# A change to a kernel

A Trainium2 kernel in raw Bass. Each change is traced through the code before it is run; then its result is given, and at the end why.

## The inputs

From the reference program:

~~~python
kernel_name = 'mk_perceiver_d1_seqx_r4_20a85d'
~~~

The reference program's inputs, by name, type and shape:

~~~text
x: float32 [8, 64, 256]
ctx_768: float32 [8, 1601, 192]
mask_BxS2_bk0: bool [8, 1601]
L0_xattn_ln_x_g: float32 [192]
L0_xattn_ln_x_b: float32 [192]
L0_xattn_ln_l_g: float32 [256]
L0_xattn_ln_l_b: float32 [256]
L0_xattn_qn_g: float32 [64]
L0_xattn_kn_g: float32 [64]
L0_xattn_Wq: float32 [256, 256]
L0_xattn_Wkv: float32 [512, 192]
L0_xattn_Wlkv: float32 [512, 256]
L0_xattn_Wo: float32 [256, 256]
L0_xattn_bo: float32 [256]
L0_attn_mu0: float32 [256]
L0_attn_W_x0: float32 [160, 256]
L0_attn_W_x2: float32 [256, 160]
L0_attn_x_bias: float32 [5, 256]
L0_attn_W_r: float32 [128, 256]
L0_attn_W_w1: float32 [64, 256]
L0_attn_W_w2: float32 [128, 64]
L0_attn_b_w2: float32 [128]
L0_attn_W_k: float32 [128, 256]
L0_attn_W_v: float32 [256, 256]
L0_attn_W_g: float32 [256, 256]
L0_attn_bonus: float32 [4, 32]
L0_attn_gn_weight: float32 [256]
L0_attn_gn_bias: float32 [256]
L0_attn_W_o: float32 [256, 256]
L0_ffn_gate_w: float32 [16, 256]
L0_ffn_e_bias: float32 [16]
L0_ffn_gate_proj: float32 [16, 128, 256]
L0_ffn_up_proj: float32 [16, 128, 256]
L0_ffn_down_proj: float32 [16, 256, 128]
L0_ffn_shared_gate_w: float32 [128, 256]
L0_ffn_shared_up_w: float32 [128, 256]
L0_ffn_shared_down_w: float32 [256, 128]
~~~

## The kernel

This version passes the check below. Parts that the changes do not touch are left out, as marked.

~~~python
from contextlib import ExitStack
import numpy as np
import concourse.bass as bass
from concourse import mybir
F32 = mybir.dt.float32
F32R = mybir.dt.float32r
BF16 = mybir.dt.bfloat16
U8 = mybir.dt.uint8
I32 = mybir.dt.int32
ALU = mybir.AluOpType
ACT = mybir.ActivationFunctionType
AX = mybir.AxisListType
P = 128
B, T, D = 8, 64, 256
S, DC = 1601, 192
H, DH = 4, 64
NT = B * T // P
# ... lines 18 to 22 left out
ROW = DC + 1
# ... lines 24 to 27 left out
NG = (FULL + 1) // 2 + 1
NPAIR = H // 2
NE, INTER, TOPK, TOPG, NGRP = 16, 128, 4, 2, 4
LEVELS = 6
TAKEN, NEVER = -2.0 ** 127, 2.0 ** 127
LN_EPS = 1e-5
# ... lines 34 to 55 left out
def build(nc, a, out):
    x_dram = a["x"].rearrange("b t d -> (b t) d").rearrange("(i p) d -> p i d", p=P)
    out_dram = out.rearrange("b t d -> (b t) d").rearrange("(i p) d -> p i d", p=P)
    with ExitStack() as ctx:
        def sb(name, shape, dt=F32):
            return ctx.enter_context(nc.sbuf_tensor(name, shape, dt))
        def sem(name):
            return ctx.enter_context(nc.semaphore(name))
        bank = ctx.enter_context(nc.psum_tensor("bank", [P, 8, 512], F32))
        ps = [bank[:, i, :] for i in range(8)]
        y_bank, misc = ps[6], ps[7]
        arena = sb("arena", [P, ARENA])
        def carve(at, *shapes, of=arena):
            views = []
            for shape in shapes:
                n = int(np.prod(shape[1:]))
                v = of[0:shape[0], at:at + n]
                if len(shape) == 3:
                    v = v.rearrange("p (a b) -> p a b", a=shape[1])
                if len(shape) == 4:
                    v = v.rearrange("p (a b c) -> p a b c", a=shape[1], b=shape[2])
                views.append(v)
                at += n
            assert at <= ARENA, at
            return (*views, at)
# ... lines 81 to 88 left out
        gu_part = [[split_a[:, 2 * i + part] for part in range(2)] for i in range(2)]
        down_part = [[split_a[:, 4 + i, part] for part in range(2)] for i in range(2)]
        x_part = [split_b[:, 2 * part:2 * part + 2] for part in range(2)]
        inter_part = [split_b[:, 4 + part] for part in range(2)]
        best = sb("best", [P, NT, 8])
        gbefore = sb("gbefore", [P, 16])
# ... lines 95 to 100 stand in the diff
        cols = sb("cols", [P, 23])
        lnl_g, lnl_b, mu0, bonus, qg, kg = (cols[:, i:j] for i, j in ((0, 2), (2, 4), (4, 6), (6, 7), (7, 8), (8, 9)))
        xbias = cols[:, 9:19].rearrange("p (c i) -> p c i", c=2)
        gnw, gnb = cols[:, 19:21], cols[:, 21:23]
        qkg = sb("qkg", [P, 1])
        wo = sb("wo", [P, 2, D])
# ... lines 107 to 121 left out
        X = sb("X", [P, NT, D])
        big = sb("big", [P, NT, D])
        st = sb("st", [P, NT, 6])
        mv = sb("mv", [P, NT, 2])
        rs = sb("rs", [P, NT])
# ... lines 127 to 131 left out
        *ctxT, at = carve(0, *[(P, 2, MROW)] * 2)
        xh0, xh1, at = carve(at, *[(P, FULL + 1, ROW)] * 2)
        *ksq, at = carve(at, *[(P, 2, D)] * 2)
        at_temp = 13056
        assert at <= at_temp
        xh2, xh3, at = carve(at_temp, *[(P, FULL + 1, ROW)] * 2)
# ... lines 138 to 144 stand in the diff
        cmv = sb("cmv", [P, 2, FULL + 1, 2])
        cve = sb("cve", [P, 2, FULL + 1])
        crs = sb("crs", [P, 2, FULL + 1])
        csd = sb("csd", [P, FULL + 1])
        sdT = sb("sdT", [FULL + 1, P])
        side_low = sb("side_low", [SMALL, 2, 256], F32R)
# ... lines 151 to 158 left out
        ysb, olat, yT, diag, mbc, row_max_part, _ = carve(0, (P, NPAIR, ROW), (P, NPAIR, P), (P, 2, NPAIR, P), (P, NPAIR, P), (P, D), (P, D), of=side)
        wt, xpb, fe, _ = carve(0, (65, B * T), (32, B * T), (P, 12, NT, NE), of=side)
        experts, at = carve(0, (P, NE + 1, 3 * 2 * INTER))
        ed = experts[:, :, 4 * INTER:]
        delta, at = carve(at, (P, 2, B * T))
        at_mixed = at
        *mixed, at_tmix = carve(at, *[(P, 2, B * T)] * 5)
        aT, _ = carve(at_mixed, (P, NT, H, P))
        sil0, sil1, inter0, inter1, at_pw = carve(at_mixed, *[(P, B * T)] * 4)
        sil, inter = [sil0, sil1], [inter0, inter1]
        *tmix, at = carve(at_tmix, *[(P, B * T)] * 2)
        on, _ = carve(at_tmix - 2 * 2 * B * T, (P, NT, D))
        rblk1, _ = carve(at_tmix, (P, H, NT, P // 2))
        xpa, rT, rkT, ew, vn, sgT, ex, ruk, rblk0, at = carve(
            at, (P, B * T), (P, B * T), (P, B * T), (P, NT, 128), (P, NT, D), (P, 2, B * T), (P, LEVELS, B * T), (P, B * T), (P, H, NT, P // 2))
        rhead = [wkv[:], big[:].rearrange("p i d -> p (i d)").rearrange("p (h k) -> p h k", h=2)]
        rblk = [rblk0, rblk1]
        acc = ex[:, 0:2, :].rearrange("p a (i d) -> p (a i) d", d=D)
        vd = delta.rearrange("p c k -> p (c k)").rearrange("p (i d) -> p i d", d=D)
        wv_mean = sb("wv_mean", [P, 2, 2 * H])
        dcoef = sb("dcoef", [P, NT, 4])
        hs = sb("hs", [P, 4, NT * H])
        fg = sb("fg", [P, 8, NT, NGRP])
        gw = sb("gw", [P, 3, NT, 16])
# ... lines 183 to 189 stand in the diff
        wkT_mm = sem("wkT_mm"); wkT_evac = sem("wkT_evac")
        lat_mm = sem("lat_mm"); vlat_mm = sem("vlat_mm"); vlat_evac = sem("vlat_evac")
        lat_sq = sem("lat_sq"); lat_ss = sem("lat_ss"); lat_r = sem("lat_r"); lat_n = sem("lat_n")
        lat_nT = sem("lat_nT"); lat_nT_evac = sem("lat_nT_evac"); lat_kT_evac = sem("lat_kT_evac")
        fold_mm = sem("fold_mm"); fold_high = sem("fold_high"); fold_low = sem("fold_low")
        refold_mm = sem("refold_mm"); refold_high = sem("refold_high"); refold_low = sem("refold_low"); key_twin = sem("key_twin")
        cstat = sem("cstat"); caggr = sem("caggr"); ctx_ready = sem("ctx_ready")
        sdT_mm = sem("sdT_mm"); sdT_evac = sem("sdT_evac")
        sd_rest = sem("sd_rest"); xs_split = sem("xs_split"); xs_rest = sem("xs_rest"); xs_early = sem("xs_early"); xs_small = sem("xs_small"); xs_side = sem("xs_side"); side_in = [sem(f"side_in{i}") for i in range(3)]
        k_mm = sem("k_mm"); k_sq = sem("k_sq"); k_ss = sem("k_ss"); k_r = sem("k_r"); s_norm = sem("s_norm"); s_max = sem("s_max")
        ls_mm = sem("ls_mm"); ls_evac = sem("ls_evac")
        max_ready = sem("max_ready"); maxT_mm = sem("maxT_mm"); max_diag = sem("max_diag"); mbc_mm = sem("mbc_mm"); mbc_evac = sem("mbc_evac")
        shifted = sem("shifted"); exp_done = sem("exp_done")
        y_part = sem("y_part"); y_mm = sem("y_mm"); y_evac = sem("y_evac"); olat_mm = sem("olat_mm"); olat_evac = sem("olat_evac")
        yT_mm = sem("yT_mm"); yT_evac = sem("yT_evac"); o_mm = sem("o_mm"); o_evac = sem("o_evac")
        res_mm = sem("res_mm"); res_add = sem("res_add")
        d_ready = sem("d_ready"); xx_ready = sem("xx_ready"); xp_mm = sem("xp_mm"); xp_act = sem("xp_act")
        wx2_zero = sem("wx2_zero"); wx2_in = sem("wx2_in"); mu_mm = sem("mu_mm"); mu_use = sem("mu_use"); mixed_even = sem("mixed_even"); mixed_odd = sem("mixed_odd")
        r_mm = sem("r_mm"); r_evac = sem("r_evac"); kk_mm = sem("kk_mm"); kk_evac = sem("kk_evac")
        w1_mm = sem("w1_mm"); w1_act = sem("w1_act"); w2_mm = sem("w2_mm"); w2_act = sem("w2_act")
        v_mm = sem("v_mm"); v_evac = sem("v_evac"); g_mm = sem("g_mm"); g_act = sem("g_act")
        e_mm = sem("e_mm"); e_act = sem("e_act"); ruk_ready = sem("ruk_ready"); dc_mm = sem("dc_mm")
        wv_centred = sem("wv_centred"); r_block = sem("r_block"); dc_evac = sem("dc_evac"); vd_ready = sem("vd_ready"); a_zero = sem("a_zero"); left_ready = sem("left_ready"); right_ready = sem("right_ready"); a_mm = sem("a_mm"); a_pick = sem("a_pick")
        av_mm = sem("av_mm"); o_sq = sem("o_sq")
        gn_var = sem("gn_var"); gn_r = sem("gn_r"); o_gated = sem("o_gated"); oT2_mm = sem("oT2_mm"); oT2_evac = sem("oT2_evac"); oT2_ready = sem("oT2_ready")
        gu_high = sem("gu_high"); gu_low = sem("gu_low"); ed_high = sem("ed_high"); ed_low = sem("ed_low")
        x_high = sem("x_high"); x_low = sem("x_low"); inter_high = sem("inter_high"); inter_low = sem("inter_low")
        gate_mm = sem("gate_mm"); gate_exp = sem("gate_exp"); comb_ready = sem("comb_ready")
        gu_mm = sem("gu_mm"); silu = sem("silu"); inter_ready = sem("inter_ready"); down_mm = sem("down_mm"); acc_done = sem("acc_done")
        pool_tick = sem("pool_tick"); vec_tick = sem("vec_tick")
# ... lines 220 to 240 left out
            return sn[(b // 2) % 2][lat_rows(b), FULL + 1, :]
        def key_banks(n):
            return (2, 4, 0)[n % 3]
        FOLD_BANK = (4, 5, 2, 3)
        def spare_bank(b):
# ... lines 246 to 252 stand in the diff
            return sn[1][:, 2 * i:2 * i + 2, :].rearrange("p a d -> p (a d)")
        @block.sync
        def _(sp):
            def load_context(b, part):
                full = a["ctx_768"][b, 0:FULL * P, :].rearrange("(p t) d -> p t d", t=FULL)
# ... lines 258 to 261 left out
            def load_turned(b, c):
# ... lines 263 to 268 left out
                if c == 1:
                    if b == 0:
                        sp.wait_ge(mask_ready, 1)
# ... lines 272 to 284 left out
            sp.dma_start(X[:], x_dram).then_inc(x_in, 16)
            for c in range(2):
                sp.dma_start(wkv_raw[0:CH[c], c, :], a["t_Wkv"][c * P:c * P + CH[c], :]).then_inc(setup_in, 16)
# ... lines 288 to 290 left out
            sp.dma_start(wq[:], a["t_Wq"].rearrange("(c p) n -> p c n", p=P)).then_inc(lat_in, 16)
            sp.dma_start(wlkv[:], a["t_Wlkv"].rearrange("(c p) n -> p c n", p=P)).then_inc(lat_in, 16)
            sp.wait_ge(pool_const, 1)
# ... lines 294 to 350 left out
            for i in range(NT):
                sp.wait_ge(acc_done, NE * NT + i + 1)
                sp.dma_start(out_dram[:, i, :], acc[:, i, :]).then_inc(stored, 16)
# ... lines 354 to 357 left out
        EXPERT = 3 * 16
        @block.gpsimd
        def _(pool):
            tick = [0]
            def then(ins):
                tick[0] += 1
# ... lines 364 to 370 stand in the diff
            for i in (0, 1):
                then(pool.memset(xh[i][:, :, DC:DC + 1], 1.0))
            pool.memset(qb[:], 0.0).then_inc(pool_const, 1)
            pool.wait_ge(pool_const, 1)
            def rstd(n):
                lo, hi = NORMS[n]
                pool.wait_ge(ln_aggr, n + 1)
                then(pool.tensor_scalar(rs[:, lo:hi], mv[:, lo:hi, 1], LN_EPS, None, ALU.add))
                pool.tensor_tensor(rs[:, lo:hi], rs[:, lo:hi], neg_half[:, 0:hi - lo], ALU.pow).then_inc(ln_rstd, 1)
            def context_scales(b):
                pool.wait_ge(caggr, 2 * b + 2)
                k = b % 2
                then(pool.tensor_scalar(cve[:, k], cmv[:, k, :, 1], LN_EPS, None, ALU.add))
                then(pool.tensor_tensor(crs[:, k], cve[:, k], neg_half[:, 0:FULL + 1], ALU.pow))
                if b:
                    pool.wait_ge(sdT_mm, b)
                pool.tensor_tensor(csd[:], cve[:, k], crs[:, k], ALU.mult).then_inc(ctx_ready, 2)
            def mask_bias():
                pool.wait_ge(mask_in_sem, 16)
                pool.tensor_scalar(mask_flat[:], mask_in[:], 1.0, -MASKED, ALU.subtract, ALU.mult).then_inc(mask_ready, 1)
            def latent_rms(half):
                pool.wait_ge(lat_ss, 4 * (half + 1))
                of_half = lambda v: v[:].rearrange("p (j x) -> p j x", j=2)[:, :, 2 * H * half:2 * H * (half + 1)]
                then(pool.tensor_scalar(of_half(qkr), of_half(qkss), 1.0 / DH, 1e-16, ALU.mult, ALU.max))
                pool.tensor_tensor(of_half(qkr), of_half(qkr), neg_half[:, 0:4 * H].rearrange("p (j x) -> p j x", j=2), ALU.pow).then_inc(lat_r, 1)
# ... lines 396 to 404 left out
                    pool.wait_ge(side_in[(n - 2) % 3], 32 * ((n - 2) // 3 + 1))
                pool.tensor_tensor(side_low[:, n % 2, 0:k], raw[0:SMALL, 1], v[0:SMALL, 2, 0:k].bitcast(F32), ALU.subtract).then_inc(xs_side, 1)
            def sd_low(b):
                pool.wait_ge(sdT_evac, b + 1)
                pool.tensor_tensor(sd_part[:, 1, :], sdT[:], sd_part[:, 0, :].bitcast(F32), ALU.subtract).then_inc(sd_rest, 1)
            def key_scales(n):
# ... lines 411 to 419 stand in the diff
            latent_rms(1)
            sd_low(0)
            split_rest(0)
            split_rest(1)
            for u in range(groups):
                b, g = divmod(u, NG)
# ... lines 426 to 431 left out
                key_scales(u)
                if u == 0:
                    pool.wait_ge(fold_mm, 4)
                    pool.wait_ge(vlat_mm, 2)
                    pool.wait_ge(lat_nT, 4)
                    for i in (2, 3):
# ... lines 438 to 447 stand in the diff
                pool.tensor_tensor(mixed[i][:, 1, :], tmix[1][:], xT[:, 1, :], ALU.add).then_inc(mixed_odd, 1)
                pool.wait_ge(mixed_odd, k + 1)
                if k == 3:
                    pool.wait_ge(r_mm, 1)
                    pool.wait_ge(w1_mm, 1)
# ... lines 453 to 456 left out
            pool.tensor_tensor(vd.rearrange("p i (h d) -> p (i h) d", h=H), vn.rearrange("p i (h d) -> p (i h) d", h=H),
                               dcoef[:].rearrange("p i h -> p (i h)").unsqueeze(2).broadcast_to([P, NT * H, DH]), ALU.mult).then_inc(vd_ready, 1)
            def gate_up_low(e):
                pool.wait_ge(gu_high, e + 1)
                pool.tensor_tensor(gu_part[e % 2][1].rearrange("p a b -> p (a b)"), experts[:, e, 0:512], gu_part[e % 2][0].rearrange("p a b -> p (a b)").bitcast(F32), ALU.subtract).then_inc(gu_low, 1)
            def down_low(e):
                pool.wait_ge(ed_high, e + 1)
                pool.tensor_tensor(down_part[e % 2][1], ed[:, e, :], down_part[e % 2][0].bitcast(F32), ALU.subtract).then_inc(ed_low, 1)
            for h in range(2):
                pool.wait_ge(gn_var, h + 1)
                part = slice(2 * H * h, 2 * H * (h + 1))
# ... lines 468 to 476 stand in the diff
                    gate_up_low(e + 2)
                if e + 1 < NE + 1:
                    down_low(e + 1)
        @block.tensor
        def _(pe):
            def mm(out_, l, r, start=True, stop=True, shared=False):
                return nc.tensor.matmul(out_, l, r, start=start, stop=stop, skip_group_check=shared)
            def keep_warm(to, n):
                for _ in range(n):
                    mm(to[:, 0:2 * P], ident[:], wo[:, 0, :])
            LATENT_BANK = (2, 3, 6, 7)
            def weight_sums():
                pe.wait_ge(pool_const, 1)
                pe.wait_ge(wkv_scaled, 1)
                for c in range(2):
                    mm(ps[4][:], ones[0:CH[c], :], wkv[0:CH[c], c, :], c == 0, c == 1)
                for c in range(2):
# ... lines 494 to 500 stand in the diff
                last.then_inc(tok_T, 1)
            def latent_queries(i):
                pe.wait_ge(tok_T_evac, 2)
                pe.wait_ge(lat_in, LATENT)
                to = ps[LATENT_BANK[i]]
                for c in range(2):
                    mm(to[:, 0:D], xT[:, c, i * P:(i + 1) * P], wq[:, c, :], c == 0, c == 1)
                for c in range(2):
                    last = mm(to[:, D:2 * D], xT[:, c, i * P:(i + 1) * P], wlkv[:, c, 0:D], c == 0, c == 1)
                last.then_inc(lat_mm, 1)
            def latent_values(k):
                for i in (2 * k, 2 * k + 1):
                    for c in range(2):
                        last = mm(ps[k][:, (i % 2) * D:(i % 2 + 1) * D], xT[:, c, i * P:(i + 1) * P], wlkv[:, c, D:2 * D], c == 0, c == 1)
                last.then_inc(vlat_mm, 1)
            def turn_queries():
                pe.wait_ge(lat_n, 2)
                for j in range(2):
                    for pair in range(NPAIR):
                        for i in range(NT):
                            last = nc.tensor.transpose(ps[LATENT_BANK[2 * j + pair]][:, i * P:(i + 1) * P], qk[:, j, i, pair * P:(pair + 1) * P], ident[:])
# ... lines 522 to 529 left out
            def turn_sd(b):
# ... lines 531 to 535 left out
                to = misc if b else ps[5]
# ... lines 537 to 544 left out
            def refold_queries(b):
# ... lines 546 to 549 left out
                for c in range(2):
                    for pair in range(NPAIR):
                        last = mm(misc[0:TWIN[c], (2 * c + pair) * P:(2 * c + pair + 1) * P], wkT[:, pair, c * P:c * P + TWIN[c]], qb[:, b * NPAIR + pair, :])
# ... lines 553 to 584 left out
            def turn_max(b):
# ... lines 586 to 594 left out
                for pair in range(NPAIR):
                    last = nc.tensor.transpose(misc[:, pair * P:(pair + 1) * P], row_max_part[:, pair * P:(pair + 1) * P], ident[:])
                last.then_inc(maxT_mm, 1)
            def spread_max(b):
                pe.wait_ge(max_diag, b + 1)
                mm(misc[:, 0:D], ones[:], diag[:].rearrange("p j k -> p (j k)")).then_inc(mbc_mm, 1)
            def context_sum(m):
# ... lines 602 to 611 left out
                if g == NG - 1:
                    for pair in range(NPAIR):
                        last = mm(y_bank[:, pair * D + ROW:pair * D + ROW + 1], lat_tile(b)[:, pair * P:(pair + 1) * P], ones[lat_rows(b), 0:1],
                                  False, pair == NPAIR - 1, shared=True)
                    last.then_inc(y_mm, 1)
            def latent_out(b):
# ... lines 618 to 623 left out
                for pair in range(NPAIR):
                    last = mm(misc[:, pair * P:(pair + 1) * P], lat_tile(b)[:, pair * P:(pair + 1) * P], vlat[lat_rows(b), b // 2, pair * P:(pair + 1) * P])
                last.then_inc(olat_mm, 1)
            def turn_sum(b):
# ... lines 628 to 631 left out
                for c in range(2):
                    for pair in range(NPAIR):
                        last = nc.tensor.transpose(misc[0:HEIGHT[c], (2 * c + pair) * P:(2 * c + pair + 1) * P], ysb[:, pair, c * P:c * P + HEIGHT[c]], ident[:])
                last.then_inc(yT_mm, 1)
            def head_out(b):
                pe.wait_ge(yT_evac, 2 * (b + 1))
                for pair in range(NPAIR):
                    to = misc[:, pair * P:(pair + 1) * P]
# ... lines 640 to 644 left out
            def project(i, to):
                pe.wait_ge(o_evac, 4 * (i + 1) if i else 8)
                if i == 0:
                    pe.wait_ge(mixer_in, MIXER)
                for c in range(NPAIR):
                    mm(to, oT[:, c, i * P:(i + 1) * P], wo[:, c, :], c == 0, False)
                last = mm(to, ones_row, bo[:], False, True)
# ... lines 652 to 658 stand in the diff
                last.then_inc(tok_T, 1)
            def first_rates(half):
                part = slice(half * 2 * P, (half + 1) * 2 * P)
                pe.wait_ge(xx_ready, 2 * (half + 1))
                for c in range(2):
                    mm(ps[2 * half][:, 0:2 * P], wx0[:, c, 0:P], mixed[0][:, c, part], c == 0, c == 1)
# ... lines 665 to 670 stand in the diff
                latent_queries(i)
            turn_key_weights()
            latent_values(0)
            latent_values(1)
            turn_sd(0)
            turn_queries()
            fold_queries()
            for u in range(steps):
# ... lines 679 to 685 left out
                if g == 0 and b == 6:
                    project(0, misc[:, 0:D])
                    project(1, misc[:, D:2 * D])
# ... lines 689 to 704 left out
                if g == 4 and b == 7:
                    pe.wait_ge(olat_evac, 6)
                    turn_tokens(0, misc)
# ... lines 708 to 890 left out
        def _(act):
# ... lines 892 to 900 left out
            def evac_values(k):
                act.wait_ge(vlat_mm, k + 1)
                A(vlat[:, 2 * k:2 * k + 2, :].rearrange("p i d -> p (i d)"), ps[k][:], ACT.Copy).then_inc(vlat_evac, 1)
            def evac_queries():
                act.wait_ge(qkg_ready, 1)
                for pair in range(NPAIR):
                    act.wait_ge(lat_nT, pair + 1)
                    for h in range(2):
                        part = slice(h * DH, (h + 1) * DH)
                        last = A(qb[part, pair::NPAIR, h * T:(h + 1) * T], ps[2 + pair][part, :].rearrange("p (b t) -> p b t", b=B), ACT.Copy,
                                 scale=qkg[part, 0:1])
                last.then_inc(lat_nT_evac, 1)
            def fold_high_part(j):
                pair, c = divmod(j, 2)
                act.wait_ge(fold_mm, j + 1)
                A(keyq[0:TWIN[c], 2 * c, 1:5, pair * P:(pair + 1) * P], ps[FOLD_BANK[j]][0:TWIN[c], :].rearrange("p (b q) -> p b q", b=4), ACT.Copy).then_inc(fold_high, 1)
            def refold_high_part(b):
                act.wait_ge(refold_mm, b - 3)
                for c in range(2):
                    last = A(keyq[0:TWIN[c], 2 * c, b % 4 + 1, :], misc[0:TWIN[c], 2 * c * P:2 * (c + 1) * P], ACT.Copy)
                last.then_inc(refold_high, 1)
            def twin(lo, hi):
                for j in range(2):
                    last = A(keyq[96:P, 2 + j, lo:hi, :], keyq[32 * j:32 * j + 32, 2, lo:hi, :].bitcast(F32), ACT.Copy)
                last.then_inc(key_twin, 1)
            def evac_sd(b):
# ... lines 927 to 929 left out
                A(sd_part[:, 0, :], (misc if b else ps[5])[0:FULL + 1, 0:P], ACT.Copy)
                A(sdT[:], (misc if b else ps[5])[0:FULL + 1, 0:P], ACT.Copy).then_inc(sdT_evac, 1)
            def split_high(n):
# ... lines 933 to 940 left out
                A(xs[n % 3][:, 0, 0:k], ctxT[b % 2][:, 0, 256 * g:256 * g + k], ACT.Copy).then_inc(xs_split, 1)
            def split_small(n):
# ... lines 943 to 946 left out
                A(xs[n % 3][0:96, 2:4, 0:k], ctxT[b % 2][0:96, 1:2, 256 * g:256 * g + k].broadcast_to([96, 2, k]), ACT.Copy).then_inc(xs_small, 1)
            def scale_context(n):
# ... lines 949 to 953 left out
                for t in tiles(g):
                    A(xh[b % 4][0:rows(t), t, 0:DC], xh[b % 4][0:rows(t), t, 0:DC], ACT.Copy, scale=crs[0:rows(t), b % 2, t:t + 1])
# ... lines 956 to 970 left out
            def evac_max(b):
# ... lines 972 to 974 left out
                A(mbc[:], misc[:, 0:D], ACT.Copy).then_inc(mbc_evac, 1)
            def evac_latent_scores(b):
# ... lines 977 to 980 left out
                A(lat_tile(b), spare_bank(b)[lat_rows(b), 0:D], ACT.Copy, scale=DH ** -0.5).then_inc(ls_evac, 1)
            def evac_turned_sum(b):
                act.wait_ge(yT_mm, b + 1)
                for c in range(2):
                    A(yT[0:HEIGHT[c], c, :, :], misc[0:HEIGHT[c], 2 * c * P:2 * (c + 1) * P].rearrange("p (j q) -> p j q", j=NPAIR), ACT.Copy).then_inc(yT_evac, 1)
            def evac_heads(b):
                act.wait_ge(o_mm, b + 1)
                for h in range(2):
                    part = slice(h * DH, (h + 1) * DH)
                    A(oT[part, :, b * T:(b + 1) * T], misc[part, 0:2 * P].rearrange("p (j k) -> p j k", j=NPAIR)[:, :, h * T:(h + 1) * T], ACT.Copy).then_inc(o_evac, 1)
            def evac_tokens(k, bank):
                act.wait_ge(tok_T, 2 + k)
                A(xT[:, :, (k % 2) * 2 * P:(k % 2 + 1) * 2 * P], bank[:].rearrange("p (c k) -> p c k", c=2), ACT.Copy).then_inc(tok_T_evac, 1)
            def first_tanh(half):
                part = slice(half * 2 * P, (half + 1) * 2 * P)
# ... lines 996 to 1001 stand in the diff
            act.wait_ge(wkT_mm, 1)
            A(wkT[:], ps[4][:, 0:388].rearrange("p (j k) -> p j k", j=NPAIR), ACT.Copy).then_inc(wkT_evac, 1)
            evac_values(0)
            evac_values(1)
            evac_sd(0)
# ... lines 1007 to 1014 left out
            for u in range(steps):
                b, g = divmod(u, NG)
                if g == 5 and b == 7:
                    evac_tokens(0, misc)
# ... lines 1019 to 1054 left out
            A(rT[:], ps[4][:], ACT.Copy).then_inc(r_evac, 1)
            for h in range(H):
                last = A(rhead[h // 2][:, h % 2, :], ps[4][:], ACT.Copy, scale=headsel[:, h:h + 1])
# ... lines 1058 to 1061 left out
            A(rkT[:], ps[6][:], ACT.Copy).then_inc(kk_evac, 1)
# ... lines 1063 to 1068 left out
            for j in range(2):
                act.wait_ge(v_mm, j + 1)
                A(vn[:, 2 * j:2 * j + 2, :], ps[j][:], ACT.Copy).then_inc(v_evac, 1)
                if j == 0:
                    act.wait_ge(dc_mm, 1)
                    A(dcoef[:].rearrange("p i h -> p (i h)"), ps[3][:, 0:NT * H], ACT.Copy).then_inc(dc_evac, 1)
# ... lines 1075 to 1077 left out
            def gate_up_high(e):
                if e >= 2:
                    act.wait_ge(gu_mm, 2 * (e - 1))
                A(gu_part[e % 2][0].rearrange("p a b -> p (a b)"), experts[:, e, 0:512], ACT.Copy).then_inc(gu_high, 1)
            def down_high(e):
                if e >= 2:
                    act.wait_ge(down_mm, 2 * (e - 1))
                A(down_part[e % 2][0], ed[:, e, :], ACT.Copy).then_inc(ed_high, 1)
# ... lines 1086 to 1089 left out
            for half in range(2):
                tl = slice(2 * half, 2 * half + 2)
                act.wait_ge(av_mm, half + 1)
                A(big[:, tl, :], ps[4 + half][:].rearrange("p (i d) -> p i d", i=2), ACT.Square).then_inc(o_sq, 1)
# ... lines 1094 to 1098 left out
            for half in range(2):
                evac_tokens(2 + half, ps[4 + half])
                part = slice(half * 2 * P, (half + 1) * 2 * P)
                A(x_part[0][:, :, part], ps[4 + half][:].rearrange("p (c k) -> p c k", c=2), ACT.Copy).then_inc(x_high, 1)
            act.wait_ge(gate_mm, 2)
            A(fe[:, 0], ps[6][:, 0:NT * NE], ACT.Exp, scale=-1.0).then_inc(gate_exp, 1)
            for e in range(NE + 1):
# ... lines 1106 to 1114 left out
                A(inter_part[0], inter[e % 2][:], ACT.Copy).then_inc(inter_high, 1)
# ... lines 1116 to 1118 left out
        def _(dve):
            V = nc.vector
            tick = [0]
            def then(ins):
                tick[0] += 1
                ins.then_inc(vec_tick, 1)
                dve.wait_ge(vec_tick, tick[0])
            def norm_stats(n, src):
                lo, hi = NORMS[n]
                for i in range(lo, hi):
                    V.bn_stats(st[:, i, :], src[:, i, :]).then_inc(ln_stats, 1)
                dve.wait_ge(ln_stats, normed(n))
                for i in range(lo, hi):
                    last = V.bn_aggr(mv[:, i, :], st[:, i, :])
                last.then_inc(ln_aggr, 1)
            def norm_apply(n, src, dst):
                dve.wait_ge(ln_rstd, n + 1)
                for i in range(*NORMS[n]):
                    V.tensor_scalar(dst[:, i, :], src[:, i, :], mv[:, i, 0:1], rs[:, i:i + 1], ALU.subtract, ALU.mult).then_inc(ln_out, 1)
            def norm_tokens(n, src, dst):
                norm_stats(n, src)
                norm_apply(n, src, dst)
            def group_stats(n):
                b, g = divmod(n, NG)
                if g == 0:
                    dve.wait_ge(ctx_in[b % 4][0], 16 * (b // 4 + 1))
                    if b >= 2:
                        dve.wait_ge(ctx_ready, 2 * (b - 1))
                if g == 3:
                    dve.wait_ge(ctx_in[b % 4][1], 32 * (b // 4 + 1))
                for i, t in enumerate(tiles(g)):
                    last = V.bn_stats(cst[0:rows(t), n % 2, i, :], xh[b % 4][0:rows(t), t, 0:DC])
                last.then_inc(cstat, 1)
                dve.wait_ge(cstat, n + 1)
                for i, t in enumerate(tiles(g)):
                    last = V.bn_aggr(cmv[0:rows(t), b % 2, t, :], cst[0:rows(t), n % 2, i, :])
                if g in (2, NG - 1):
                    last.then_inc(caggr, 1)
            def latent_sums(i):
                dve.wait_ge(lat_sq, i + 1)
                sq = kn_sq(i).rearrange("p (j h d) -> p j h d", j=2, h=H)
                for j in range(2):
                    V.tensor_reduce(qkss[:, (j * NT + i) * H:(j * NT + i + 1) * H], sq[:, j], AX.X, ALU.add).then_inc(lat_ss, 1)
            def scale_latents(half):
                dve.wait_ge(lat_r, half + 1)
                for i in (2 * half, 2 * half + 1):
                    for j in range(2):
                        last = V.tensor_tensor(qk[:, j, i, :].rearrange("p (h d) -> p h d", h=H),
                                               ps[(2, 3, 6, 7)[i]][:, j * D:(j + 1) * D].rearrange("p (h d) -> p h d", h=H),
                                               qkr[:, (j * NT + i) * H:(j * NT + i + 1) * H].unsqueeze(2).broadcast_to([P, H, DH]), ALU.mult)
# ... lines 1169 to 1180 left out
            def refold_low_part(b):
                dve.wait_ge(refold_high, b - 3)
                for c in range(2):
                    last = V.tensor_tensor(keyq[0:HEIGHT[c], 2 * c + 1, b % 4 + 1, :], misc[0:HEIGHT[c], 2 * c * P:2 * (c + 1) * P],
# ... lines 1185 to 1192 left out
            def key_sums(n):
# ... lines 1194 to 1198 left out
                then(V.tensor_reduce(kss[0:r, n % 2, 0:k].rearrange("p t h -> p (t h)"), ksq[n % 2][0:r, 0:k, :].rearrange("p t (h d) -> p (t h) d", h=H), AX.X, ALU.add))
                if g == 0:
                    dve.wait_ge(ctx_ready, 2 * (b + 1))
                V.scalar_tensor_tensor(kg_[0:r, n % 2, 0:k], cve[0:r, b % 2, 2 * g:2 * g + k].unsqueeze(2).broadcast_to([r, k, H]), DH * 1e-16,
                                       kss[0:r, n % 2, 0:k], ALU.mult, ALU.max).then_inc(k_ss, 1)
            def norm_scores(n):
# ... lines 1205 to 1209 left out
                V.tensor_tensor(sn[b % 2][0:r, 2 * g:2 * g + k, :].rearrange("p t (h q) -> p t h q", h=H),
                                bank[0:r, key_banks(n):key_banks(n) + k, D:2 * D].rearrange("p t (h q) -> p t h q", h=H),
                                kr[0:r, n % 2, 0:k].unsqueeze(3).broadcast_to([r, k, H, T]), ALU.mult).then_inc(s_norm, 1)
# ... lines 1213 to 1232 left out
            def max_diagonal(b):
                dve.wait_ge(maxT_mm, b + 1)
                then(V.tensor_reduce(qmax[:], misc[:, 0:D].rearrange("p (j k) -> p j k", j=NPAIR), AX.X, ALU.max))
                V.tensor_tensor(diag[:], ident[:].unsqueeze(1).broadcast_to([P, NPAIR, P]), qmax[:].unsqueeze(2).broadcast_to([P, NPAIR, P]), ALU.mult).then_inc(max_diag, 1)
# ... lines 1237 to 1246 left out
            def evac_sum(b):
                dve.wait_ge(y_mm, b + 1)
                y = y_bank.rearrange("p (j d) -> p j d", j=NPAIR)
                then(V.tensor_reduce(lsum[:], y[:, :, DC:ROW + 1], AX.X, ALU.add))
# ... lines 1251 to 1253 left out
                V.tensor_tensor(ysb[:], y[:, :, 0:ROW], rl[:].unsqueeze(2).broadcast_to([P, NPAIR, ROW]), ALU.mult).then_inc(y_evac, 1)
            def evac_latent_out(b):
                dve.wait_ge(olat_mm, b + 1)
                if b:
                    dve.wait_ge(o_mm, b)
                V.tensor_tensor(olat[:], misc[:, 0:2 * P].rearrange("p (j d) -> p j d", j=NPAIR), rl[:].unsqueeze(2).broadcast_to([P, NPAIR, P]), ALU.mult).then_inc(olat_evac, 1)
            def residual_stats(half, from_):
                tl = slice(2 * half, 2 * half + 2)
# ... lines 1262 to 1268 stand in the diff
                for c in range(2):
                    xv = xT[:, c, part].rearrange("p (b t) -> p b t", t=T)
                    dv = delta[:, c, part].rearrange("p (b t) -> p b t", t=T)
                    V.tensor_tensor(dv[:, :, 1:T], xv[:, :, 0:T - 1], xv[:, :, 1:T], ALU.subtract)
                    V.tensor_scalar(dv[:, :, 0:1], xv[:, :, 0:1], -1.0, None, ALU.mult).then_inc(d_ready, 1)
                for c in range(2):
                    dve.wait_ge(d_ready, 2 * half + c + 1)
                    V.scalar_tensor_tensor(mixed[0][:, c, part], delta[:, c, part], mu0[:, c:c + 1], xT[:, c, part], ALU.mult, ALU.add).then_inc(xx_ready, 1)
# ... lines 1277 to 1279 left out
            V.memset(raw(keyq[SMALL:96, 3, :, :]), 0.0).then_inc(keyq_const, 1)
            dve.wait_ge(keyq_const, 1)
            dve.wait_ge(x_in, 16)
            norm_stats(0, X)
            dve.wait_ge(setup_in, SETUP)
            for c in range(2):
# ... lines 1286 to 1297 stand in the diff
            last.then_inc(wkv_ready, 1)
            V.tensor_copy(wkv[SMALL:SMALL + 2, 1, :], ps[5][0:2, :]).then_inc(wkv_ready, 2)
            dve.wait_ge(wkv_ready, 3)
            for c in range(2):
                V.tensor_copy(keyq[0:TWIN[c], 2 * c, 0, :], wkv[0:TWIN[c], c, 0:D]).then_inc(wk_split, 1)
            dve.wait_ge(wk_split, 2)
            for c in range(2):
                V.tensor_tensor(keyq[0:HEIGHT[c], 2 * c + 1, 0, :], wkv[0:HEIGHT[c], c, 0:D], keyq[0:HEIGHT[c], 2 * c, 0, :].bitcast(F32), ALU.subtract)
# ... lines 1306 to 1312 stand in the diff
            scale_latents(0)
            scale_latents(1)
            evac_latent_keys()
            for j in range(4):
                fold_low_part(j)
            for n in range(NG, LEAD):
                group_stats(n)
            for u in range(steps):
                b, g = divmod(u, NG)
                if u == 6 * NG + 1:
# ... lines 1323 to 1329 stand in the diff
                    evac_latent_out(b - 2)
                if u < groups:
                    key_sums(u)
                if u + 2 in EARLY:
                    early_low(u + 2)
                if g == 0 and 2 <= b <= 5:
# ... lines 1336 to 1340 left out
                if g in (2, 3) and 0 <= u - SHIFT < groups:
                    shift_scores(u - SHIFT)
                if 0 <= u - 1 < groups:
                    norm_scores(u - 1)
                    running_max(u - 1)
                if u + LEAD < groups:
# ... lines 1347 to 1353 stand in the diff
            then(V.tensor_reduce(wv_mean[:, 0, :], by_head(wv), AX.X, ALU.add))
            then(V.tensor_scalar(wv_mean[:, 1, :], wv_mean[:, 0, :], 1.0 / DH, None, ALU.mult))
            V.tensor_tensor(by_head(wv), by_head(wv), wv_mean[:, 1, :].unsqueeze(2).broadcast_to([P, 2 * H, DH]), ALU.subtract).then_inc(wv_centred, 1)
            for k, i in enumerate(ORDER):
                for c in range(2):
                    s = 2 * k + c
# ... lines 1360 to 1362 left out
                    V.scalar_tensor_tensor(tmix[c][:], ps[s % 4][:], xbias[:, c, i:i + 1], delta[:, c, :], ALU.add, ALU.mult).then_inc(mu_use, 1)
                    if c == 1:
                        dve.wait_ge(mu_use, s)
                        V.tensor_tensor(mixed[i][:, 0, :], tmix[0][:], xT[:, 0, :], ALU.add).then_inc(mixed_even, 1)
# ... lines 1367 to 1369 left out
            V.scalar_tensor_tensor(ruk[:], rT[:], bonus[:, 0:1], rkT[:], ALU.mult, ALU.mult).then_inc(ruk_ready, 1)
            def left_side(lv):
# ... lines 1372 to 1374 left out
                V.tensor_tensor(left(ex[:, lv, :]), left(ex[:, lv, :]), left(rkT), ALU.mult).then_inc(left_ready, 1)
            def right_side(lv):
# ... lines 1377 to 1385 left out
                for k in range(2):
                    last = V.tensor_tensor(rblk[lv % 2][:, 2 * k:2 * k + 2].rearrange("p h i q -> p h (i q)").rearrange("p h (n m) -> p h n m", m=m),
                                           each.unsqueeze(1).broadcast_to([P, 2, B * T // (2 * m), m]),
                                           rhead[k].rearrange("p h (n s m) -> p h n s m", s=2, m=m)[:, :, :, 1], ALU.mult)
# ... lines 1390 to 1401 left out
            def variance(half):
                dve.wait_ge(o_sq, half + 1)
                V.tensor_reduce(hs[:, 1, 2 * H * half:2 * H * (half + 1)], heads(big, half), AX.X, ALU.add).then_inc(gn_var, 1)
            def normalise(half):
                part = slice(2 * H * half, 2 * H * (half + 1))
                dve.wait_ge(gn_r, half + 1)
                V.tensor_tensor(heads(on, half), ps[4 + half][:].rearrange("p (x d) -> p x d", d=DH),
                                hs[:, 2, part].unsqueeze(2).broadcast_to([P, 2 * H, DH]), ALU.mult).then_inc(o_gated, 1)
            def gate(half):
                dve.wait_ge(oT2_evac, 2 * (half + 1))
                dve.wait_ge(g_act, 2)
                part = slice(half * 2 * P, (half + 1) * 2 * P)
                V.tensor_tensor(oT2[:, :, part], oT2[:, :, part], sgT[:, :, part], ALU.mult).then_inc(oT2_ready, 1)
            def residual_mixer(half):
                tl = slice(2 * half, 2 * half + 2)
# ... lines 1417 to 1426 stand in the diff
                V.tensor_tensor(x_part[1][:, :, part], xT[:, :, part], x_part[0][:, :, part].bitcast(F32), ALU.subtract).then_inc(x_low, 1)
            dve.wait_ge(e_act, NT)
            left_side(1)
            right_side(1)
            dve.wait_ge(a_zero, 1)
            for lv in range(LEVELS):
# ... lines 1433 to 1445 left out
            def gated(e):
                dve.wait_ge(silu, e + 1)
                dve.wait_ge(gu_mm, 2 * e + 2)
                V.tensor_tensor(inter[e % 2][:], sil[e % 2][:], ps[2 * (e % 2) + 1][:], ALU.mult).then_inc(inter_ready, 1)
# ... lines 1450 to 1452 left out
            def accumulate(e, tls):
                for i in tls:
# ... lines 1455 to 1458 left out
                    if e >= 1:
                        V.scalar_tensor_tensor(acc[:, i, :], y, fe[:, 7, i, e - 1:e], acc[:, i, :], ALU.mult, ALU.add).then_inc(acc_done, 1)
                    else:
                        V.tensor_tensor(acc[:, i, :], acc[:, i, :], y, ALU.add).then_inc(acc_done, 1)
# ... lines 1463 to 1465 left out
            then(V.tensor_scalar(flat(1), flat(0), 1.0, None, ALU.add))
            then(V.reciprocal(flat(2), flat(1)))
            then(V.tensor_tensor(F(3), F(2), ebias[:].unsqueeze(1).broadcast_to([P, NT, NE]), ALU.add))
# ... lines 1469 to 1478 left out
            then(V.tensor_tensor(G(7), G(4), G(5), ALU.add))
            def ranks(src, n, table, w_, dst):
# ... lines 1481 to 1485 left out
                then(V.tensor_tensor(m_(1), m_(1), table.unsqueeze(1).broadcast_to([P, NT, n * n]), ALU.mult))
                then(V.tensor_tensor(m_(1), m_(1), m_(0), ALU.add))
                then(V.tensor_reduce(dst, w_[1].rearrange("p i a b -> p (i a) b"), AX.X, ALU.add))
# ... lines 1489 to 1491 left out
            then(V.tensor_tensor(flat(4).rearrange("p (g e) -> p g e", e=4), q4, G(1).broadcast_to([P, NT * NGRP, 4]), ALU.mult))
# ... lines 1493 to 1501 left out
            then(V.tensor_scalar(flat(5), flat(4), 0.0, None, ALU.add))
# ... lines 1503 to 1511 left out
            then(V.scalar_tensor_tensor(flat(6), flat(8), TAKEN, flat(2), ALU.is_equal, ALU.mult))
            then(V.tensor_reduce(hs[:, 0, 0:NT], F(6), AX.X, ALU.add))
            then(V.tensor_scalar(hs[:, 0, 4:4 + NT], hs[:, 0, 0:NT], 1e-20, None, ALU.add))
            then(V.reciprocal(hs[:, 0, 8:8 + NT], hs[:, 0, 4:4 + NT]))
            then(V.tensor_scalar(hs[:, 0, 12:12 + NT], hs[:, 0, 8:8 + NT], 2.5, None, ALU.mult))
            then(V.tensor_tensor(F(7), F(6), hs[:, 0, 12:12 + NT].unsqueeze(2).broadcast_to([P, NT, NE]), ALU.mult))
# ... lines 1518 to 1524 left out
def kernel(**inputs):
# ... lines 1526 to 1530 left out
    twice = lambda k: np.concatenate([f[k], f[k]])[:, None]
# ... lines 1532 to 1535 left out
    arrays["v_cols"] = np.ascontiguousarray(np.concatenate(
        [halves("L0_xattn_ln_l_g", P), halves("L0_xattn_ln_l_b", P), halves("L0_attn_mu0", P), f["L0_attn_bonus"].reshape(P, 1),
         twice("L0_xattn_qn_g"), twice("L0_xattn_kn_g"), f["L0_attn_x_bias"].reshape(5, 2, P).transpose(2, 1, 0).reshape(P, 10),
# ... lines 1539 to 1550 left out
    arrays["p_mask"] = np.ascontiguousarray(np.concatenate([lead, mask[:, FULL * P:], np.ones((B, MROW - S), np.int32)], axis=1).reshape(P, MPIECE))
# ... lines 1552 to 1561 left out
~~~

## The check

Each version is built for the chip and then run in the instruction-level simulator with its race detector on. The run must end, and the outputs must be finite and agree with the reference within bounds. A version can fail by a data race, a semaphore race, a deadlock, NaN or inf, wrong values, a read of memory that it has not written, or a refusal by the build. The simulator fills memory that was never written with NaN and refuses most reads of bytes that still belong to an earlier tile.

## Change 1, to the kernel above

~~~diff
--- before.py
+++ after.py
@@ -95,6 +95,8 @@
         neg_half = sb("neg_half", [P, 64])
         ones = sb("ones", [P, P])
         ones_row = ones[0:1, :]
+        early_out = sb("early_out", [P, 1])
+        twice = sb("twice", [P, 2, NT])
         wkv = sb("wkv", [P, 2, 2 * D])
         lnx = sb("lnx", [P, 6])
         lnx_g, lnx_b = lnx[:, 0:2], lnx[:, 2:6]
@@ -138,7 +140,7 @@
         xh = [xh0, xh1, xh2, xh3]
         *sn, at = carve(at, *[(P, FULL + 2, D)] * 2)
         vlat, qb, part_max, at = carve(at, (P, NT, D), (P, B * NPAIR, P), (P, 2, D))
-        xn, wkv_raw, wq, wlkv, qk, _ = carve(at_temp, (P, NT, D), (P, 2, 2 * D), (P, 2, D), (P, 2, 2 * D), (P, 2, NT, D))
+        wkv_raw, wq, wlkv, qk, _ = carve(at_temp, (P, 2, 2 * D), (P, 2, D), (P, 2, 2 * D), (P, 2, NT, D))
         klT = big[:].rearrange("p i d -> p (i d)").rearrange("p (a k) -> p a k", a=NPAIR)
         wkT = sb("wkT", [P, NPAIR, 194])
         cst = sb("cst", [P, 2, 2, 6])
@@ -183,7 +185,7 @@
         x_in = sem("x_in"); lat_in = sem("lat_in"); setup_in = sem("setup_in"); mixer_in = sem("mixer_in"); expert_in = sem("expert_in")
         ctx_in = [[sem(f"ctx_in{i}_{k}") for k in range(2)] for i in range(4)]; ctxT_in = [sem(f"ctxT_in{i}") for i in range(2)]; sd_in = [sem(f"sd_in{i}") for i in range(2)]
         mask_in_sem = sem("mask_in_sem"); stored = sem("stored")
-        pool_const = sem("pool_const"); mask_ready = sem("mask_ready")
+        pool_const = sem("pool_const"); ones_ready = sem("ones_ready"); mask_ready = sem("mask_ready")
         ln_stats = sem("ln_stats"); ln_aggr = sem("ln_aggr"); ln_rstd = sem("ln_rstd"); ln_out = sem("ln_out")
         tok_T = sem("tok_T"); tok_T_evac = sem("tok_T_evac")
         wkv_scaled = sem("wkv_scaled"); wkv_sums = sem("wkv_sums"); wkv_ready = sem("wkv_ready"); keyq_const = sem("keyq_const"); qkg_ready = sem("qkg_ready"); wk_split = sem("wk_split")
@@ -246,7 +248,7 @@
             return ps[key_banks(b * NG - 1) + 1] if b else misc
         block = ctx.enter_context(nc.Block())
         ORDER = [1, 0, 2, 3, 4]
-        NORMS = [(0, NT), (0, NT), (0, 2), (2, 4), (0, 2), (2, 4)]
+        NORMS = [(0, NT), (0, 2), (2, 4), (0, 2), (2, 4)]
         def normed(n):
             return sum(hi - lo for lo, hi in NORMS[:n + 1])
         def kn_sq(i):
@@ -364,7 +366,8 @@
                 ins.then_inc(pool_tick, 1)
                 pool.wait_ge(pool_tick, tick[0])
             then(pool.memset(neg_half[:], -0.5))
-            then(pool.memset(ones[:], 1.0))
+            pool.memset(ones[:], 1.0).then_inc(ones_ready, 1)
+            pool.wait_ge(ones_ready, 1)
             for i in range(2):
                 then(pool.memset(ctxT[i][SMALL:96, 1, :], 0.0))
             then(pool.memset(cmv[:].rearrange("p a t k -> p (a t k)"), 1.0))
@@ -411,9 +414,18 @@
                 pool.wait_ge(k_ss, n + 1)
                 r, k = shape(n)
                 pool.tensor_tensor(kr[0:r, n % 2, 0:k], kg_[0:r, n % 2, 0:k], neg_half[0:r, 0:4 * k].rearrange("p (t h) -> p t h", h=H), ALU.pow).then_inc(k_r, 1)
+            def rstd_twice():
+                pool.wait_ge(ln_aggr, 1)
+                v, w = twice[:, 0], twice[:, 1]
+                then(pool.tensor_scalar(v, mv[:, :, 1], LN_EPS, None, ALU.add))
+                then(pool.tensor_tensor(v, v, neg_half[:, 0:NT], ALU.pow))
+                then(pool.tensor_tensor(w, v, v, ALU.mult))
+                then(pool.tensor_tensor(w, w, mv[:, :, 1], ALU.mult))
+                then(pool.tensor_scalar(w, w, LN_EPS, None, ALU.add))
+                then(pool.tensor_tensor(w, w, neg_half[:, 0:NT], ALU.pow))
+                pool.tensor_tensor(rs[:], v, w, ALU.mult).then_inc(ln_rstd, 1)
+            rstd_twice()
             mask_bias()
-            rstd(0)
-            rstd(1)
             then(pool.memset(wx2a[:], 0.0))
             context_scales(0)
             latent_rms(0)
@@ -438,10 +450,10 @@
                         last = pool.memset(xh[i][:, :, DC:DC + 1], 1.0)
                     last.then_inc(wx2_zero, 1)
                 if u == 6 * NG + 1:
-                    rstd(2)
-            rstd(3)
+                    rstd(1)
+            rstd(2)
             pool.wait_ge(o_evac, 2 * B)
-            pool.wait_ge(ln_rstd, 4)
+            pool.wait_ge(ln_rstd, 3)
             then(pool.memset(wt[64:65, :], 1.0))
             for k, i in enumerate(ORDER):
                 pool.wait_ge(mu_use, 2 * k + 2)
@@ -468,9 +480,9 @@
                 then(pool.tensor_scalar(hs[:, 2, part], hs[:, 1, part], 1.0 / DH, LN_EPS, ALU.mult, ALU.add))
                 pool.tensor_tensor(hs[:, 2, part], hs[:, 2, part], neg_half[:, 0:2 * H], ALU.pow).then_inc(gn_r, 1)
             gate_up_low(0)
+            rstd(3)
+            gate_up_low(1)
             rstd(4)
-            gate_up_low(1)
-            rstd(5)
             down_low(0)
             for e in range(NE + 1):
                 if e + 2 < NE + 1:
@@ -494,7 +506,7 @@
                     last = mm(ps[5][0:2, :], lnx_b[0:CH[c], 2 * c:2 * c + 2], wkv_raw[0:CH[c], c, :], c == 0, c == 1)
                 last.then_inc(wkv_sums, 1)
             def turn_latents():
-                pe.wait_ge(ln_out, 2 * NT)
+                pe.wait_ge(ln_out, NT)
                 for i in range(NT):
                     for c in range(2):
                         last = nc.tensor.transpose(ps[c][:, i * P:(i + 1) * P], big[:, i, c * P:(c + 1) * P], ident[:])
@@ -652,7 +664,7 @@
                 if i % 2:
                     last.then_inc(res_mm, 1)
             def turn_tokens(k, to):
-                pe.wait_ge(ln_out, normed(2 + k))
+                pe.wait_ge(ln_out, normed(1 + k))
                 for i in (2 * (k % 2), 2 * (k % 2) + 1):
                     for c in range(2):
                         last = nc.tensor.transpose(to[:, c * 2 * P + (i % 2) * P:c * 2 * P + (i % 2 + 1) * P], big[:, i, c * P:(c + 1) * P], ident[:])
@@ -665,6 +677,9 @@
                 for c in range(2):
                     last = mm(ps[2 * half + 1][0:32, 0:2 * P], wx0[:, c, P:160], mixed[0][:, c, part], c == 0, c == 1)
                 last.then_inc(xp_mm, 1)
+            pe.wait_ge(ones_ready, 1)
+            for _ in range(24):
+                mm(misc[:, 0:P], ones[:], ones[:])
             weight_sums()
             turn_latents()
             for i in range(NT):
@@ -996,6 +1011,8 @@
                 act.wait_ge(xp_mm, half + 1)
                 A(xpa[:, part], ps[2 * half][:, 0:2 * P], ACT.Tanh).then_inc(xp_act, 1)
                 A(xpb[:, part], ps[2 * half + 1][0:32, 0:2 * P], ACT.Tanh).then_inc(xp_act, 1)
+            act.wait_ge(ones_ready, 1)
+            A(early_out[:], ones[:, 0:1], ACT.Copy)
             evac_latents()
             for i in range(NT):
                 square_latents(i)
@@ -1262,7 +1279,7 @@
                 dve.wait_ge(res_mm, half + 1)
                 V.tensor_tensor(X[:, tl, :], X[:, tl, :], from_.rearrange("p (i d) -> p i d", i=2), ALU.add).then_inc(res_add, 1)
                 dve.wait_ge(res_add, half + 1)
-                norm_stats(2 + half, X)
+                norm_stats(1 + half, X)
             def differences(half):
                 dve.wait_ge(tok_T_evac, 3 + half)
                 part = slice(half * 2 * P, (half + 1) * 2 * P)
@@ -1286,12 +1303,8 @@
                 last = V.tensor_scalar(wkv[0:CH[c], c, :], wkv_raw[0:CH[c], c, :], lnx_g[0:CH[c], c:c + 1], None, ALU.mult)
             last.then_inc(wkv_scaled, 1)
             V.tensor_tensor(qkg[:], qg[:], kg[:], ALU.mult).then_inc(qkg_ready, 1)
-            norm_apply(0, X, xn)
-            dve.wait_ge(ln_out, NT)
-            norm_stats(1, xn)
             group_stats(0)
-            group_stats(1)
-            norm_apply(1, xn, big)
+            norm_apply(0, X, big)
             dve.wait_ge(wkv_sums, 1)
             for c in range(2):
                 last = V.scalar_tensor_tensor(wkv[0:CH[c], c, :], ps[4][0:CH[c], :], -1.0 / DC, wkv[0:CH[c], c, :], ALU.mult, ALU.add)
@@ -1306,7 +1319,7 @@
             for j in range(2):
                 last = V.tensor_copy(keyq[96:P, 2 + j, 0, :], keyq[32 * j:32 * j + 32, 2, 0, :].bitcast(F32))
             last.then_inc(wk_split, 1)
-            for n in range(2, NG):
+            for n in range(1, NG):
                 group_stats(n)
             for i in range(NT):
                 latent_sums(i)
@@ -1323,7 +1336,7 @@
                     residual_stats(0, misc)
                 if u == 7 * NG + 2:
                     dve.wait_ge(ls_mm, B)
-                    norm_apply(2, X, big)
+                    norm_apply(1, X, big)
                 if g not in (2, 3) and 0 <= u - SHIFT < groups:
                     shift_scores(u - SHIFT)
                 if g == 4 and 2 <= b <= B + 1:
@@ -1347,7 +1360,7 @@
                     group_stats(u + LEAD)
             differences(0)
             residual_stats(1, ps[5])
-            norm_apply(3, X, big)
+            norm_apply(2, X, big)
             differences(1)
             dve.wait_ge(mixer_in, MIXER)
             by_head = lambda v: v[:].rearrange("p c (h d) -> p (c h) d", h=H)
@@ -1417,10 +1430,10 @@
                 dve.wait_ge(res_mm, 3 + half)
                 V.tensor_tensor(acc[:, tl, :], X[:, tl, :], ps[2 + half][:].rearrange("p (i d) -> p i d", i=2), ALU.add).then_inc(res_add, 1)
                 dve.wait_ge(res_add, 3 + half)
-                norm_stats(4 + half, acc)
+                norm_stats(3 + half, acc)
                 if half:
                     tokens_low(0)
-                norm_apply(4 + half, acc, big)
+                norm_apply(3 + half, acc, big)
             def tokens_low(half):
                 dve.wait_ge(x_high, half + 1)
                 part = slice(half * 2 * P, (half + 1) * 2 * P)
~~~

### Trace

1. Inventory, in diff order.
 - Two SBUF tensors are added: `early_out` [P,1] and `twice` [P,2,NT].
 - `xn` leaves the temp carve, so `wkv_raw`, `wq`, `wlkv` and `qk` each start 1024 elements lower.
 - Semaphore `ones_ready` is added.
 - `NORMS` loses one (0,NT) entry.
 - Pool: the `ones` memset signals `ones_ready` instead of the tick. `rstd_twice()` replaces `rstd(0)`, `rstd(1)` and goes before `mask_bias()`. Later calls become `rstd(1..4)`, and the `ln_rstd` wait goes from 4 to 3.
 - PE: `turn_latents` waits for NT, `turn_tokens` for `normed(1 + k)`; 24 warm-up matmuls write `misc`.
 - ACT: one Copy of `ones` into `early_out`.
 - DVE: the second normalisation goes, `group_stats(1)` moves into the later loop, and norm indices drop by one.

2. Is the single normalisation the same function? The old path formed xn = (x-m)·r with r = (var+eps)^-0.5, then normalised xn. Its mean is 0 and its variance var·r². `rstd_twice` sets v = var+eps, v = v^-0.5, w = v·v, w = w·var, w = w+eps, w = w^-0.5, rs = v·w. That is r·(var·r²+eps)^-0.5. `norm_apply(0, X, big)` then gives (x-m)·rs. The algebra agrees up to fp32 rounding.

3. Shapes and sources inside `rstd_twice`. `twice[:, 0]` and `twice[:, 1]` are [P,4]; `mv[:, :, 1]` is [P,4] with an 8-byte step; `neg_half[:, 0:NT]` and `rs[:]` are [P,4]. All are SBUF fp32 on GpSimd, using ops Pool already has here (add, mult, pow). `neg_half` is filled through `then`, so it has landed. Each of the six in-place steps is closed by `then`, which waits on its tick; the last increments `ln_rstd`. `twice` is written at v and w before any read of either. The host lambda named `twice` lives in `kernel`, not in `build`.

4. Counts for the norms. `NORMS` = (0,4),(0,2),(2,4),(0,2),(2,4), so `normed` gives 4, 6, 8, 10, 12.
 - First: `norm_stats(0, X)` makes 4 `ln_stats`, then `ln_aggr` = 1. `rstd_twice` waits for 1 and sets `ln_rstd` = 1. `norm_apply(0)` waits for 1, and `ln_out` reaches 4. `turn_latents` waits for NT = 4.
 - Middle: `residual_stats(0)` calls `norm_stats(1)`, waits `ln_stats` 6, `ln_aggr` = 2; `rstd(1)` waits for 2, `ln_rstd` = 2; `norm_apply(1)` brings `ln_out` to 6; `turn_tokens(0)` waits `normed(1)` = 6.
 - Half 1: `norm_stats(2)`, `rstd(2)` gives `ln_rstd` = 3, which is exactly `pool.wait_ge(ln_rstd, 3)`. `ln_out` = 8 = `normed(2)`.
 - Last: `norm_stats(3)` and `(4)` meet `rstd(3)` and `rstd(4)` (`ln_aggr` 4 and 5), and `turn_tokens(2)`, `(3)` wait for 10 and 12. No count is off.

5. Could `mv` or `rs` be overwritten while still needed? `mv` now holds its values from `norm_stats(0)` until `norm_apply(0)`, both on DVE. `group_stats(0)` between them writes only `cst` and `cmv`. The next writer of `mv` is `norm_stats(1)` near u = 43, behind a `res_mm` wait that rests on the whole latent path, which starts from `ln_out` 4. Pool's read of `mv` finished before `ln_rstd`. `rs[:, 0:2]` is rewritten by `rstd(1)` only after `ln_aggr` 2, which follows that same chain.

6. The `ones` change. The memset increments `ones_ready` to 1, and Pool waits for it before going on. Readers that use `pool_const` are covered, since `pool_const` is incremented later by Pool. The tick list counts only `then` calls, so dropping one leaves it consistent. PE and ACT wait `ones_ready` 1, the only increment.

7. Warm-up matmuls: `mm(misc[:, 0:P], ones[:], ones[:])`, fp32 operands of 128 by 128, output 512 bytes in bank 7, start and stop both true. Does anyone share bank 7 then? The first later PE user printed is `latent_queries(3)` through `LATENT_BANK[3]` = 7, with `start` on its own columns. Matmuls complete in program order and the region is overwritten there. DVE and ACT readers of bank 7 wait on sums from after that. No collision appears. The ACT Copy writes a private [P,1] tensor that nobody reads.

8. Does moving `mask_bias()` behind `ln_aggr` form a cycle? `mask_ready` gates `load_turned(0, 1)` on SP. `ln_aggr` needs `x_in` and DVE's `keyq_const`, and DVE reaches `norm_stats(0, X)` before `setup_in`. The X load is printed before `sp.wait_ge(pool_const, 1)`, and its own issue has no printed wait on the mask. Where `load_turned(0, 1)` is called is left out. It writes `ctxT`, whose Pool memset precedes `pool_const`, so a call ahead of X would be strange. The chain runs forward.

9. Does `group_stats(0)` before `norm_apply(0)` hang? It waits `ctx_in[0][0]` 16, an SP load into `xh[0]`. That load was already needed before the old `norm_apply(1)`, so nothing after the latent transposes can gate it. No printed SP wait uses `ln_out`. The group order 0, 1..6 keeps `cstat` at n+1 and `caggr` at 2 after group 6. `wkv_sums` does not depend on group 1.

10. The moved carve. NG = 7 with FULL = 12, ROW = 193, so `xh2` is 13056 to 15565 and `xh3` 15565 to 18074. Old: `wkv_raw` 14080, `wq` 15104, `wlkv` 15616, `qk` 16640 to 18688. New: `wkv_raw` 13056, `wq` 14080, `wlkv` 14592 to 15616, `qk` 15616 to 17664. `qk` no longer touches `sn[0]`, which helps. But `wlkv` now lies mostly under `xh2` instead of `xh3`. Can batch 2 land before `latent_values` has read it? Pool's own writes to `xh[2]` and `xh[3]` wait `fold_mm` 4, `vlat_mm` 2 and `lat_nT` 4, which cover every reader of the temp region. The SP gate for the batch 2 load is in left-out lines. If it waited only for the readers of the old `xh2` overlay, it would race; nothing printed says so.

11. Correction to step 10's reach: `wkv_raw` and `wq` under `xh2` are no new kind of overlap, since `xh2` covered both before (`wq` up to 15565). Only `wlkv` is new there. `qk` stays clear of `xh2`. Space grows by 36 data bytes per partition; the total cannot be formed.

12. Weighing. The norm arithmetic, all renumbered counts, the `ones_ready` handshake and bank 7 close on printed lines. The riskiest new access is the batch 2 context load over `wlkv`. The closing line visible is Pool's `pool.wait_ge(vlat_mm, 2)` for its part, with SP's gate unseen. The forecast is a pass, with a data race as the residual risk.

Verdict before the run: it passes the check (chance of passing: 83 in 100).

### Result

The version failed with a data race.

~~~text
RaceCondition: Single-core race (core 0)
WRITE(cmv) without proper synchronization with prior op WRITE(cmv) which is Pool instruction #9, but this WRITE is only synchronized with Pool instructions through #4.
Prior Instruction I-392 :  PL Memset wait:S[pool_tick]>=3 out=[dt.float32@cmv_set:[[52, 128], [1, 52]]] mode=Const constant=1065353216  update:S[pool_tick]++1
Current Instruction I-4259 : DVE BNStatsAggregate wait:S[cstat]>=1 out=[dt.float32@cmv_set:[[52, 128], [1, 2]]] in=[dt.float32@cst_set:[[24, 128], [1, 6]]] 
~~~

## Trying a fix

The message sets Pool's memset of `cmv` (Pool #9, issued after `pool_tick` 3) against the first `bn_aggr` of `group_stats(0)` on DVE. DVE is ordered behind Pool only through #4; its wait on `cstat` 1 counts DVE's own statistics. Before the change, `norm_apply(0, X, xn)` stood in front of `group_stats(0)`, and its wait on `ln_rstd` 1 ordered DVE behind `rstd(0)`, which follows the memset. Change 1 puts `group_stats(0)` before `norm_apply(0, X, big)`, so that wait now comes too late and the ones may overwrite means and variances. A repair has to order DVE behind the memset. `pool_const` 1 comes after the `then` that closes it and needs nothing from DVE. Waiting there keeps the new order; swapping the calls would undo it. Later groups follow in DVE order.

~~~diff
--- before.py
+++ after.py
@@ -1304,4 +1304,5 @@
             last.then_inc(wkv_scaled, 1)
             V.tensor_tensor(qkg[:], qg[:], kg[:], ALU.mult).then_inc(qkg_ready, 1)
+            dve.wait_ge(pool_const, 1)
             group_stats(0)
             norm_apply(0, X, big)
~~~

The new wait stands before every DVE write of `cmv`, and the memset's tick has been waited for before Pool issues the `qb` memset that raises `pool_const`. Pool's printed start up to there waits only on itself, so no cycle arises, and no space is added. PE and SP already wait for the same count. The remaining risk is a second fault hidden so far: the batch 2 load over the moved `wlkv`, whose gate on SP is left out. A pass is more likely than not. Chance of passing: 75 in 100.

The patched version passed the check.

The pass confirms that the added wait orders DVE behind Pool's `cmv` memset; the patched version was not run on a chip. It is a cure. The count also covers the later memsets of `xh[0]`, `xh[1]` and `qb`, so `group_stats(0)` gives up possible overlap with those. No part of change 1 is taken back. The printed code shows no other place to mend. The `wlkv` overlay behind an unseen SP gate drew no objection.

## Why change 1 failed

Two writes of the same bytes by different engines need a semaphore path between them; that rule comes from the message. Before the change the path was borrowed: `norm_apply(0, X, xn)` waited for its scales, and Pool computed those after its opening memsets.

The Trainium skill, on its page "Trainium Architecture — The Big Picture", calls unsynced concurrent access to the same memory a real hazard. On a chip a late memset would put 1.0 over means and variances; nothing printed excludes it (not run).

The trace in hindsight. Step 9 went wrong. It took up exactly the move, "Does `group_stats(0)` before `norm_apply(0)` hang?", but asked only about deadlock and counts. It never asked what the `ln_rstd` wait had ordered besides `rs`. Step 5 named the write too, "writes only `cst` and `cmv`", and looked only for a clash with `mv`. Listing the printed waits ahead of `group_stats(0)` would have shown that none is a Pool signal issued after the memset, leaving at most an indirect path through the SP loads behind `setup_in` and `ctx_in`, which had to be treated as open rather than assumed.

Step 3 calls all six closed steps in-place, but the first writes `v` from `mv` and the third writes `w` from `v`; the slip has no effect on the ordering. The norm counts in step 4 and the carve offsets in step 10 recount correctly. The `wlkv` overlay suspected in step 10 stands unchanged in the patched version, so the check did not object to it.

To carry over. When a block is moved ahead of a call that contains a cross-engine wait, list every buffer the block reads or writes and check which conflicting accesses by other engines, an initialising memset among them, that wait had ordered, even when the wait's stated purpose is another operand. Each of them needs some other semaphore path once the block stands ahead of the wait.
